# A change to a kernel

A Trainium2 kernel in raw Bass. Each change is traced through the code before it is run; then its result is given, and at the end why.

## The inputs

From the reference program:

~~~python
kernel_name = 'mk_seq_preln_d1_jaxref_r4_a4c478'
~~~

The reference program's inputs, by name, type and shape:

~~~text
L0_attn_x: float32 [1, 4096, 256]
L0_attn_q_w: float32 [256, 256]
L0_attn_q_b: float32 [256]
L0_attn_k_w: float32 [256, 256]
L0_attn_k_b: float32 [256]
L0_attn_v_w: float32 [256, 256]
L0_attn_v_b: float32 [256]
L0_attn_conv_w: float32 [256, 1, 3]
L0_attn_conv_b: float32 [256]
L0_attn_out_w: float32 [256, 256]
L0_attn_out_b: float32 [256]
L0_ffn_fast_b: float32 [16, 16]
L0_ffn_w_fc: float32 [1024, 256]
L0_ffn_w_proj: float32 [256, 1024]
L0_ffn_u: float32 [1024, 16]
L0_ffn_v: float32 [16, 256]
L0_ffn_gate: float32 []
~~~

## The kernel

This version passes the check below. Parts that the changes do not touch are left out, as marked.

~~~python
from contextlib import ExitStack
import concourse.bass as bass
from concourse import mybir
F32 = mybir.dt.float32
F32R = mybir.dt.float32r
BF16 = mybir.dt.bfloat16
ALU = mybir.AluOpType
ACT = mybir.ActivationFunctionType
AX_X = mybir.AxisListType.X
P = 128
BANK = 512
LN_EPS = 1e-5
SCALE_MIN = 1e-5
Q_PART = (0, 0, 1)
K_PART = (0, 1, 0)
HALVES = 2
# ... lines 17 to 20 left out
        self.at = {}
        self.before = {}
        self.count = {}
        self.newest = {}
    def lend(self, key, keep=False):
        bank = min((i for i in self.banks if i not in self.kept),
                   key=lambda i: (self.age(i), self.banks.index(i)))
        k = self.count.get(bank, 0)
        if key[0] != "s":
            self.count[bank] = k + 1
        self.at[key] = (bank, k)
        self.before[key] = self.newest.get(bank, (None, None))[0]
        self.newest[bank] = (key, len(self.at))
        if keep:
            self.kept.add(bank)
    def release(self, key):
        bank = self.at[key][0]
        self.kept.discard(bank)
        self.newest[bank] = (key, len(self.at))
    def age(self, bank):
        return self.newest.get(bank, (None, 0))[1]
def build_layer(nc, x, q_wT, q_b, k_wT, k_b, v_wT, v_b, conv_w, conv_b, o_wT, o_b,
                fast_bT, w_fc, w_proj, uT, v_lr, gate, ident_f, out):
    N, C = x.shape
    NK = N // 2
    D = 16
    H = C // D
    KC = C // P
    F = w_fc.shape[0]
    FT = F // P
    R = uT.shape[0]
    G = 4
    NG = H // G
    CH = BANK
    NCH = N // CH
    QT = CH // P
    NB = NCH * NG
    KT = NK // P
    STEPS = NB * KT
    SPLIT = len(Q_PART) * D
    ROWS = SPLIT + HALVES
    ROW_TILE = 64
    HP = H // 2
    GP = G // 2
    VW = D + 1
    SC = 1024
    NSC = N // SC
    SK = SC // 2
    ST = SC // P
    LEAD = 4
    SLOTS = 4
    RING = 2 * G
    HT = QT // 2
    HN = HT * P
    HC = HP // KC
    AHEAD = 3
    PIECES = 2
    PIECE = CH // PIECES
    SCALE = float(D) ** -0.5
    LAST = NCH - 1
    with ExitStack() as ctx:
        def sb(name, shape, dt=F32):
            return ctx.enter_context(nc.sbuf_tensor(name, shape, dt))
        def lent(name, shape, dt=F32):
            with nc.sbuf_tensor(name, shape, dt) as t:
                return t
        def sem(name):
            return ctx.enter_context(nc.semaphore(name))
        keys = sb("keys", [P, HP, NK], F32R)
        queries = sb("queries", [P, SLOTS, GP, CH], F32R)
        keys_raw, queries_raw = keys[:, :, :].bitcast(F32), queries[:, :, :, :].bitcast(F32)
        xnT = lent("xnT", [P, KC, 1 + N])
        hidden = sb("hidden", [P, HALVES, FT, CH], F32R)
# ... lines 94 to 96 left out
        probs = [ring[:, i * CH:(i + 1) * CH] for i in range(RING)]
# ... lines 98 to 101 left out
        with nc.sbuf_tensor("sel", [P, HALVES, HC, P], F32R) as sel, \
                nc.sbuf_tensor("kpart", [P, HALVES, CH], F32R) as kpart:
# ... lines 104 to 108 left out
        xds = [b.rearrange("p (k n) -> p k n", k=KC) for b in
               (prep[:, 0:KC * SK], prep[:, KC * SK:2 * KC * SK],
                x_slice2[:, 0:KC * SK], x_slice2[:, KC * SK:2 * KC * SK])]
# ... lines 112 to 114 left out
        oT = sb("oT", [P, CH])
# ... lines 116 to 119 left out
        x1 = sb("x1", [P, QT, C])
# ... lines 121 to 133 stand in the diff
        rstd = sb("rstd", [P, NSC * ST])
        shift = sb("shift", [P, NSC * ST])
        half = sb("half", [P, NSC * ST])
        ident = sb("ident", [P, P])
# ... lines 138 to 144 left out
        cw = sb("cw", [P, KC, 3])
        cb = sb("cb", [P, KC])
        fbT = sb("fbT", [R, R])
# ... lines 148 to 154 stand in the diff
        proj_rows = prep[:, 0:F]
        proj_tmp = [prep[:, F:F + BANK], prep[:, F + BANK:F + 2 * BANK]]
# ... lines 157 to 159 left out
        PV_BANK = 2
        pv_bank = banks[PV_BANK]
# ... lines 162 to 172 left out
        s_mrows = sem("s_mrows")
# ... lines 174 to 176 left out
        s_filled = {i: sem(f"s_filled{i}") for i in range(8) if i != PV_BANK}
        s_emptied = {i: sem(f"s_emptied{i}") for i in range(8) if i != PV_BANK}
        s_init = sem("s_init")
# ... lines 180 to 187 left out
        s_taps = sem("s_taps")
        s_conv_pool = sem("s_conv_pool")
# ... lines 190 to 198 left out
        s_mparts = sem("s_mparts")
# ... lines 200 to 202 left out
        s_sums = sem("s_sums")
# ... lines 204 to 207 left out
        s_rows2 = sem("s_rows2")
        s_hidden = sem("s_hidden")
# ... lines 210 to 218 stand in the diff
        turns = [[("turn", s, h, k) for h in range(ST // QT) for k in range(KC)] for s in range(NSC)]
        key_uses = [[("k", s, c) for c in range(KC)] for s in range(NSC)]
        sel_uses = [[("sel", s, hp) for hp in range(HC)] for s in range(NSC)]
# ... lines 222 to 234 stand in the diff
            if i == 0:
                return [("low",)]
# ... lines 237 to 242 left out
        def tail_uses(c, i):
# ... lines 244 to 247 left out
            if i in (5, 6):
# ... lines 249 to 265 stand in the diff
        BLOCK_UNITS = QT * GP * NSC
        PER_STEP = BLOCK_UNITS // KT
        before_loop = BLOCK_UNITS + 3 * PER_STEP
        goal = [before_loop]
        for step in range(STEPS):
# ... lines 271 to 273 left out
        for b in range(NB):
            if b == NB - 1:
                table.banks.extend(LATE_BANKS)
            for kt in range(KT):
# ... lines 278 to 283 left out
                if kt == 2 and b > 0:
# ... lines 285 to 291 stand in the diff
            table.lend(("h", LAST, f))
# ... lines 293 to 295 left out
        for h in range(2):
            table.lend(("back", LAST, h))
# ... lines 298 to 305 stand in the diff
            return NSC + 2 * c + h
        def tensor(e):
            def lend(key):
                i, k = USE[key]
                old = table.before[key]
                if old is None:
                    if i in LATE_BANKS:
                        e.wait_ge(s_max, len(UNITS))
                elif old[0] == "s":
                    e.wait_ge(s_exp, old[1] + 1)
                else:
                    e.wait_ge(s_emptied[i], USE[old][1] + 1)
                return i, banks[i]
# ... lines 319 to 349 left out
            def values_of(s, pair):
                i, bank = lend(("v", s, pair))
                for j in range(2):
                    o, kt = bank[:, j * C:(j + 1) * C], pair * 2 + j
                    for k in range(KC):
                        ins = e.matmul(o, xds[s][:, k, kt * P:(kt + 1) * P], vw[:, k, :], start=(k == 0),
                                       stop=(k == KC - 1))
                ins.then_inc(s_filled[i], 1)
            def queries_of(pair):
                c, hc = pair // KC, pair % KC
                i, bank = lend(("q", pair))
                if pair == 0:
                    e.wait_ge(s_qbs, 2)
                    for k in range(KC):
                        emptied(("turn", 0, 0, k))
                for k in range(KC):
                    ins = e.matmul(bank, qw[:, k, hc * P:(hc + 1) * P], xnT[:, k, 1 + c * CH:1 + (c + 1) * CH],
                                   start=(k == 0), stop=(k == KC - 1))
                ins.then_inc(s_filled[i], 1)
            def max_scores(first, end):
                for u in range(first, end):
# ... lines 371 to 387 left out
                    if j:
                        ins.then_inc(s_unit, 1)
                return end
# ... lines 391 to 397 stand in the diff
                    e.wait_ge(s_mrows, G * 16 * (b + 1))
# ... lines 399 to 401 left out
                e.matmul(bank, keys[rows, b % NG * GP + g // 2, kt * P:(kt + 1) * P],
# ... lines 403 to 409 stand in the diff
                    e.wait_ge(s_exp, G * (step + 1))
                    if step == 0:
# ... lines 412 to 428 stand in the diff
            def weights(i):
# ... lines 430 to 494 left out
            def narrow(c, k, units):
                i = USE["n", c, k][0]
                for f in units:
                    for j in range(HALVES):
                        ins = e.matmul(banks[i], w2[:, f, k * P:(k + 1) * P], hidden[:, j, f, :],
                                       start=(f == 0 and j == 0), stop=(f == FT - 1 and j == HALVES - 1))
                if units[-1] == FT - 1:
                    ins.then_inc(s_filled[i], 1)
            def turn_back(c, h):
                i, bank = lend(("back", c, h))
                for k in range(KC):
                    emptied(("n", c, k))
                for j in range(HT):
                    q = HT * h + j
                    for k in range(KC):
                        ins = e.transpose(bank[:, j * C + k * P:j * C + (k + 1) * P], yT[:, k, q * P:(q + 1) * P],
                                          ident[:, :])
                ins.then_inc(s_filled[i], 1)
            def segment(c, i):
# ... lines 514 to 519 left out
                elif i in (5, 6):
# ... lines 521 to 535 stand in the diff
            queries_of(0)
# ... lines 537 to 551 left out
            for c in range(KC):
                keys_of(2, c)
                early = max_scores(early, early + 4)
            place_keys(2)
            for c in range(KC):
# ... lines 557 to 574 stand in the diff
                for g in range(G):
# ... lines 576 to 598 left out
            for f in range(FT + LATE_LAG):
                if f < FT:
                    widen(LAST, f)
                if f == LATE_LAG - 1:
# ... lines 603 to 613 stand in the diff
                e.wait_ge(s_filled[i], k + 1)
                return i, banks[i]
            def layer_norm_stats(group, tiles, t0):
                for t, tokens in enumerate(tiles):
                    ins = e.bn_stats(stats[:, t0 + t, :], tokens)
# ... lines 619 to 651 left out
            def lower_queries(pair):
                i, k = USE["q", pair]
                hc = pair % KC
                parts = query_parts(pair)
                e.wait_ge(s_qhalf, pair + 1)
                e.scalar_tensor_tensor(out=parts[1], in0=banks[i], scalar=qbs[:, hc:hc + 1],
                                       in1=parts[0].bitcast(F32), op0=ALU.add, op1=ALU.subtract) \
                    .then_inc(s_emptied[i], 1)
# ... lines 660 to 706 left out
            def weights(i):
# ... lines 708 to 713 left out
                        scales_of_fc(f)
# ... lines 715 to 721 stand in the diff
                    scales(FT + c, proj_rows, F, wstats[:, c, :])
            def project(c, h):
                i, bank = filled(("o", c, h))
                tiles = x1[:, HT * h:HT * (h + 1), :]
                group = norm_group(c, h)
                e.wait_ge(s_biased, c + 1)
                j, k = USE["o", c, h]
                e.tensor_tensor(tiles, bank.rearrange("p (t c) -> p t c", t=HT), tiles, ALU.add) \
                    .then_inc(s_emptied[i], 1)
                e.wait_ge(s_emptied[j], k + 1)
                if c == 0 and h == 0:
# ... lines 733 to 739 stand in the diff
                i, bank = filled(("back", c, h))
                tiles = x1[:, HT * h:HT * (h + 1), :]
                e.tensor_tensor(tiles, bank.rearrange("p (t c) -> p t c", t=HT), tiles, ALU.add) \
                    .then_inc(s_emptied[i], 1)
            def segment(c, i):
                if c < 0:
# ... lines 746 to 753 stand in the diff
                e.wait_ge(s_filled[i], k + 1)
# ... lines 755 to 757 left out
            def lower_x2_late(h):
# ... lines 759 to 761 left out
                e.tensor_tensor(xT_lo[:, :, at], banks[i].rearrange("p (k n) -> p k n", k=KC),
# ... lines 763 to 774 stand in the diff
            e.tensor_scalar(qbs[:, :], qb[:, :], SCALE, None, ALU.mult).then_inc(s_qbs, 1)
            e.tensor_scalar(qw[:, :, :], qw[:, :, :], SCALE, None, ALU.mult).then_inc(s_qbs, 1)
# ... lines 777 to 793 left out
            lower_keys(3)
# ... lines 795 to 802 stand in the diff
                if kt == KT - LEAD - 1 and b + 1 < NB:
# ... lines 804 to 809 left out
                    segment(c, i)
# ... lines 811 to 825 stand in the diff
            def filled(key):
                i, k = USE[key]
                e.wait_ge(s_filled[i], k + 1)
                return i, banks[i]
            def normalise_slice(s):
                e.wait_ge(s_norm, 4 * (s + 1))
                for t in range(1, ST, 2):
                    tokens, col = xs[s][:, t, :], s * ST + t
                    e.activation(tokens, tokens, ACT.Identity, bias=shift[:, col:col + 1],
                                 scale=rstd[:, col:col + 1]).then_inc(s_xn_act, 1)
            def turn_slice(s):
                for h in range(ST // QT):
                    for k in range(KC):
# ... lines 839 to 853 stand in the diff
            def copy_keys(s):
# ... lines 855 to 868 left out
            def round_queries(pair):
                i, bank = filled(("q", pair))
                hc = pair % KC
                e.wait_ge(s_qbs, 1)
                if pair > 1:
                    e.wait_ge(*stored(pair - 1))
                e.activation(query_parts(pair)[0], bank, ACT.Identity, bias=qbs[:, hc:hc + 1], scale=1.0) \
                    .then_inc(s_qhalf, 1)
# ... lines 877 to 884 left out
            def place_max(b):
                i, bank = filled(("place", b))
                if b:
# ... lines 888 to 898 stand in the diff
                        for k in range(KC):
                            i, m = USE["turn", n * CH // (ST * C), ST // QT - 1, k]
                            e.wait_ge(s_filled[i], m + 1)
# ... lines 902 to 916 stand in the diff
                    j, bank = filled(("w1", f))
# ... lines 918 to 945 left out
                    .then_inc(s_xT_late, 1)
# ... lines 947 to 966 stand in the diff
                    e.wait_ge(s_scales, 4 * (FT + KC))
                e.activation(yT[:, k, :], bank, ACT.Identity, bias=0.0, scale=wstats[:, k, 0:1]) \
                    .then_inc(s_emptied[i], 1)
            def segment(c, i):
# ... lines 971 to 974 left out
                elif i in (5, 6):
# ... lines 976 to 983 stand in the diff
# ... lines 984 to 987 left out
# ... lines 988 to 1000 stand in the diff
# ... lines 1001 to 1005 left out
# ... lines 1006 to 1012 stand in the diff
                if kt == KT - LEAD + 1 and b + 1 < NB:
                    place_max(b + 1)
                if (b, kt) in query_at:
                    round_queries(query_at[b, kt])
# ... lines 1017 to 1034 stand in the diff
            def norm(group, t0, tiles):
                at = slice(t0, t0 + tiles)
                e.wait_ge(s_aggr, group + 1)
# ... lines 1038 to 1049 left out
            def normalise_slice(s):
                for t in range(0, ST, 2):
# ... lines 1052 to 1065 stand in the diff
            def choose_rows():
# ... lines 1067 to 1071 left out
            def add_value_bias(s):
                for pair in range(SK // P // 2):
# ... lines 1074 to 1079 left out
                    e.tensor_tensor(v, v, vb_all[:, :].rearrange("p (h d) -> p h d", d=D).unsqueeze(1)
                                    .broadcast_to([P, 2, H, D]), ALU.add).then_inc(s_values, 1)
            def split_max(b):
                if b:
# ... lines 1084 to 1094 stand in the diff
                e.tensor_scalar(t2, w, wstat[:, 2:3], None, ALU.is_lt).then_inc(s_tern, 1)
                e.wait_ge(s_tern, done + 2)
# ... lines 1097 to 1109 left out
            def ternary_of_proj(c, h):
                e.wait_ge(s_scales, 4 * (FT + c + 1))
                ternary(6 * FT + 5 * (2 * c + h), proj_rows[:, h * BANK:(h + 1) * BANK], *proj_tmp, wstats[:, c, :],
                        False)
            def weights(i):
                if i == 1:
                    for f in range(AHEAD - 1):
                        ternary_of_fc(f)
                elif 2 <= i < 2 + FT:
# ... lines 1119 to 1126 stand in the diff
                    e.wait_ge(s_late, 5 * 16)
# ... lines 1128 to 1151 left out
            def square(n, key, buf, f):
                i, k = USE[key]
                e.wait_ge(s_emptied[i], k + 1)
                e.tensor_tensor(buf, buf, buf, ALU.mult).then_inc(s_hidden, 1)
                e.wait_ge(s_hidden, 3 * n + 1)
                e.tensor_scalar(hidden[:, 0, f, :], buf, 1.0, 1.0, ALU.mult, ALU.mult).then_inc(s_hidden, 1)
                e.wait_ge(s_hidden, 3 * n + 2)
                e.tensor_tensor(hidden[:, 1, f, :], buf, hidden[:, 0, f, :].bitcast(F32), ALU.subtract) \
                    .then_inc(s_hidden, 1)
            def widen(c, f):
# ... lines 1162 to 1168 stand in the diff
                elif i == 0:
# ... lines 1170 to 1174 left out
                elif 7 <= i < 7 + FT:
# ... lines 1176 to 1188 stand in the diff
            choose_rows()
# ... lines 1190 to 1192 left out
            normalise_slice(2)
# ... lines 1194 to 1208 stand in the diff
                if kt == KT - LEAD - 1 and b + 1 < NB:
                    split_max(b + 1)
                for c, i in segments.get((b, kt), ()):
                    segment(c, i)
# ... lines 1213 to 1218 stand in the diff
            def row_of_all(vec):
# ... lines 1220 to 1234 left out
            def store_queries(pair):
                parts = query_parts(pair)
                e.wait_ge(s_qhalf, pair + 1)
                e.dma_start(q_parts[pair, 0, :, :], parts[0].bitcast(F32)).then_inc(s_qout[pair % 2], 16)
                i, k = USE["q", pair]
                e.wait_ge(s_emptied[i], k + 1)
                e.dma_start(q_parts[pair, 1, :, :], parts[1].bitcast(F32)).then_inc(s_qout[pair % 2], 16)
# ... lines 1242 to 1252 left out
            def place_max(b):
                i, k = USE["place", b]
# ... lines 1255 to 1270 stand in the diff
                    else:
# ... lines 1272 to 1294 left out
            def store(c, h):
                i, k = USE["back", c, h]
                e.wait_ge(s_emptied[i], k + 1)
                e.dma_start(rows(out, c)[:, HT * h:HT * (h + 1), :], x1[:, HT * h:HT * (h + 1), :]).then_inc(s_store, 16)
            def segment(c, i):
                if c < 0:
# ... lines 1301 to 1308 stand in the diff
                             (vw, contraction(v_wT)), (vb_all[:, :], row_of_all(v_b).broadcast_to([P, C])),
# ... lines 1310 to 1313 left out
            for dst, src in ((ob_all[:, :], row_of_all(o_b).broadcast_to([P, C])),
# ... lines 1315 to 1321 stand in the diff
                            keys_raw[at:at + HALVES, HC:HC + 1, :].broadcast_to([HALVES, HC - 1, NK])).then_inc(s_minus, 16)
            store_queries(0)
            load_queries(0)
# ... lines 1325 to 1333 stand in the diff
                    place_max(b + 1)
# ... lines 1335 to 1393 left out
~~~

## The check

Each version is built for the chip and then run in the instruction-level simulator with its race detector on. The run must end, and the outputs must be finite and agree with the reference within bounds. A version can fail by a data race, a semaphore race, a deadlock, NaN or inf, wrong values, a read of memory that it has not written, or a refusal by the build. The simulator fills memory that was never written with NaN and refuses most reads of bytes that still belong to an earlier tile. The race detector takes semaphore waits and drains, with what follows from them, as order. Queue order serves between TensorE's matmuls and transposes, except in the row-tile case below; on another engine it does not order a compute instruction's write after an earlier compute instruction's read, whatever the distance. It also counts as data races, when nothing orders them, two engines on one PSUM bank and 32-partition quadrant, reads included; two matmuls from different row tiles of one tiling mode into one bank and quadrant; and two Pool instructions in which different Q7 cores both read or both write the same 16 partitions, the cores being counted from each operand's start partition. A wait on an engine's compute instruction covers its earlier compute instructions. Most reads of SBUF or PSUM bytes last written under another tensor's name are refused, padding included.

## Change 1, to the kernel above

~~~diff
--- before.py
+++ after.py
@@ -121,13 +121,13 @@
         xs = [b.rearrange("p (t c) -> p t c", t=ST) for b in
               (ring[:, 0:ST * C], ring[:, ST * C:2 * ST * C], x_slice2[:, :], x_slice3[:, :])]
         qw = lent("qw", [P, KC, C])
-        relu = [sb("relu0", [P, BANK]), sb("relu1", [P, BANK])]
+        relu = sb("relu", [P, BANK])
         mrows = sb("mrows", [P, CH])
         kparts1 = (mrows[:, :].bitcast(F32R), ow[:, :, :].rearrange("p k c -> p (k c)").bitcast(F32R))
         maxes = sb("maxes", [P, 2, QT, G, NSC])
         maxs = sb("maxs", [P, QT, G])
-        mparts = sb("mparts", [P, P])
-        mcols = mparts[:, 0:HALVES * QT * G].rearrange("p (r j h t) -> p r j h t", r=2, j=HALVES, h=GP)
+        mparts = sb("mparts", [P, QT, P])
+        mcols = mparts[:, :, :].rearrange("p t (g w) -> p t g w", g=G)
         rden = sb("rden", [P, QT, G])
         stats = sb("stats", [P, NSC * ST, 6])
         meanvar = sb("meanvar", [P, NSC * ST, 2])
@@ -148,7 +148,7 @@
         vlr = sb("vlr", [R, C])
         uTs = x1[0:R, :, :].rearrange("r t c -> r (t c)")
         gcol = sb("gcol", [R, 1])
-        low = vlr
+        low = sb("low", [R, C])
         wstats = sb("wstats", [P, 3, 4])
         fc_rows = [prep[:, i * C:(i + 1) * C] for i in range(AHEAD)]
         fc_tmp = [prep[:, i * C:(i + 1) * C] for i in (AHEAD, AHEAD + 1)]
@@ -210,9 +210,7 @@
         s_w1_hi = sem("s_w1_hi")
         s_xT = sem("s_xT")
         s_xT_late = sem("s_xT_late")
-        s_square_late = sem("s_square_late")
-        s_upper_late = sem("s_upper_late")
-        s_lower_late = sem("s_lower_late")
+        s_hidden_dve = sem("s_hidden_dve")
         RING_BANKS = (0, 1, 3)
         LATE_BANKS = (4, 5, 6, 7)
         table = BankTable(RING_BANKS)
@@ -222,13 +220,13 @@
         value_uses = [[("v", s, pair) for pair in range(SK // P // 2)] for s in range(NSC)]
         prologue = [*turns[0], ("q", 0), *turns[1], *key_uses[0], *sel_uses[0], *turns[2], *key_uses[1],
                     *sel_uses[1], *turns[3], *key_uses[2], *sel_uses[2], *key_uses[3], *sel_uses[3],
-                    *value_uses[0], *value_uses[1], *value_uses[2], ("place", 0), *value_uses[3], ("low",), ("q", 1)]
+                    *value_uses[0], *value_uses[1], *value_uses[2], ("place", 0), *value_uses[3]]
         for key in prologue:
             table.lend(key)
         WEIGHT_SEGS = 2 + FT + KC * 7
-        TAIL_GROUPS = ((0, 1), (2, 3), (), (5, 6), (7, 8), (9, 10), (11, 12), (13, 14), (15,), (16,), (17, 18))
+        TAIL_SEGS = 21
         LATE_LAG = 3
-        STAGE_KT = (3, 6, 9, 12)
+        STAGE_KT = (3, 5, 7, 9, 11, 15)
         QUERY_KT = (1, 4, 7, 10)
         WEIGHT_KT = (0, 3, 5, 8, 11, 14)
         def weight_uses(i):
@@ -249,17 +247,20 @@
                 return [("tx", c, i - 5)]
             if 7 <= i < 7 + FT:
                 return [("h", c, i - 7)]
-            if i in (15, 16):
-                return [("n", c, i - 15)]
-            return [("back", c, i - 17)] if i >= 17 else []
-        query_at = {(p // len(QUERY_KT), QUERY_KT[p % len(QUERY_KT)]): p + 2 for p in range(NB // 2 - 2)}
+            if i in (15, 17):
+                return [("n", c, (i - 15) // 2)]
+            return [("back", c, i - 19)] if i >= 19 else []
+        def free_of(c, i):
+            return ("n", c, (i - 15) // 2) if c >= 0 and i in (16, 18) else None
+        query_at = {(p // len(QUERY_KT), QUERY_KT[p % len(QUERY_KT)]): p + 1 for p in range(NB // 2 - 1)}
         segments = {}
-        pending = [[(-1, i)] for i in range(1, WEIGHT_SEGS)]
+        pending = [(-1, i) for i in range(WEIGHT_SEGS)]
         for b in range(NB):
             for kt in (WEIGHT_KT if b < NG else STAGE_KT):
-                if kt == STAGE_KT[0] and b >= NG and b % NG == 0:
-                    pending = [[(b // NG - 1, i) for i in group] for group in TAIL_GROUPS]
-                segments[b, kt] = pending[0] if pending else []
+                now = []
+                if kt == 3 and b >= NG and b % NG == 0:
+                    now, pending = pending, [(b // NG - 1, i) for i in range(TAIL_SEGS)]
+                segments[b, kt] = now + pending[:1]
                 pending = pending[1:]
         UNITS = [(0, q, gp, s) for s in range(NSC) for q in range(QT) for gp in range(GP)]
         UNITS += [(b, q, gp, s) for b in range(1, NB) for q in range(QT) for gp in range(GP) for s in range(NSC)]
@@ -285,7 +286,9 @@
                     table.lend(("div", b - 1))
                 for c, i in segments.get((b, kt), ()):
                     for key in (tail_uses(c, i) if c >= 0 else weight_uses(i)):
-                        table.lend(key)
+                        table.lend(key, keep=key[0] == "n")
+                    if free_of(c, i):
+                        table.release(free_of(c, i))
         for key in [("div", NB - 1)] + [(what, LAST, h) for what in ("ta", "o", "tx") for h in range(2)]:
             table.lend(key)
         for f in range(FT):
@@ -298,8 +301,6 @@
         USE = table.at
         def query_parts(pair):
             return [queries[:, SLOTS - 1, j, :] if pair == 0 else xT_lo[:, j, :] for j in range(HALVES)]
-        def tap_buf(s, k, i):
-            return probs[4 * (s - 2) + 2 * k + i // 2]
         def stored(pair):
             return s_qout[pair % 2], HALVES * 16 * (pair // 2 + 1)
         def norm_group(c, h):
@@ -391,7 +392,9 @@
             def place_max(b):
                 i, bank = lend(("place", b))
                 e.wait_ge(s_mparts, 2 * (b + 1))
-                e.transpose(bank[:, 0:P], mparts[:, :], ident[:, :]).then_inc(s_filled[i], 1)
+                for q in range(QT):
+                    ins = e.transpose(bank[:, q * P:(q + 1) * P], mparts[:, q, :], ident[:, :])
+                ins.then_inc(s_filled[i], 1)
             def score_tile(b, kt, g):
                 n = (b * KT + kt) * G + g
                 if kt == 0 and g == 0:
@@ -403,7 +406,7 @@
                          queries[rows, b % SLOTS, g // 2, :]).then_inc(s_score, 1)
             def times_v(step, piece):
                 b, kt = divmod(step, KT)
-                whole = kt == 0
+                whole = kt in (0, KT - 1)
                 if whole and piece < PIECES - 1:
                     return
                 if whole or piece == 0:
@@ -412,17 +415,16 @@
                         e.wait_ge(s_values, KT // 2)
                         e.wait_ge(s_pv_zero, 1)
                     elif kt == 0:
-                        e.wait_ge(s_sums, PIECES * b)
+                        e.wait_ge(s_sums, b)
                 cols = slice(piece * PIECE, (piece + 1) * PIECE) if not whole else slice(0, CH)
                 for g in range(G):
                     ins = e.matmul(pv_bank[32 * g:32 * g + VW, cols], values[:, kt, b % NG * G + g, :],
-                                   probs[(G * step + g) % RING][:, cols], start=(kt == 0), stop=(kt == KT - 1),
-                                   skip_group_check=True)
+                                   probs[(G * step + g) % RING][:, cols], start=(kt == 0), stop=(kt == KT - 1))
                 if piece == PIECES - 1:
                     ins.then_inc(s_pv, 1)
             def divide_sums(b):
                 i, bank = lend(("div", b))
-                e.wait_ge(s_sums, PIECES * (b + 1))
+                e.wait_ge(s_sums, b + 1)
                 for q in range(QT):
                     ins = e.transpose(bank[:, q * P:(q + 1) * P], oT[:, q * P:(q + 1) * P], ident[:, :])
                 ins.then_inc(s_filled[i], 1)
@@ -521,15 +523,17 @@
                     turn_x2(c, i - 5)
                 elif 7 <= i < 7 + FT:
                     widen(c, i - 7)
-                elif i in (15, 16):
-                    lend(("n", c, i - 15))
+                elif i in (15, 17):
+                    lend(("n", c, (i - 15) // 2))
                     if i == 15:
                         e.wait_ge(s_hidden, 3 * FT * (c + 1))
                         if c == 0:
                             emptied(("w2t", KC - 1, 1))
-                    narrow(c, i - 15, range(FT))
-                elif i >= 17:
-                    turn_back(c, i - 17)
+                    narrow(c, (i - 15) // 2, range(FT // 2))
+                elif i in (16, 18):
+                    narrow(c, (i - 15) // 2, range(FT // 2, FT))
+                elif i >= 19:
+                    turn_back(c, i - 19)
             early = 0
             turn_half(0, 0)
             turn_half(0, 1)
@@ -557,18 +561,18 @@
                 keys_of(3, c)
                 early = max_scores(early, early + 4)
             place_keys(3)
-            for s in range(3):
+            for s in range(2):
                 for pair in range(2):
                     values_of(s, pair)
                     early = max_scores(early, early + 4)
+            early = max_scores(early, 2 * BLOCK_UNITS)
+            for pair in range(2):
+                values_of(2, pair)
             early = max_scores(early, early + 4)
             place_max(0)
             for pair in range(2):
                 values_of(3, pair)
-                early = max_scores(early, early + 4)
             early = max_scores(early, 2 * before_loop)
-            weights(0)
-            queries_of(1)
             for step in range(STEPS):
                 b, kt = divmod(step, KT)
                 at, end = 2 * goal[step], 2 * goal[step + 1]
@@ -603,11 +607,19 @@
                     for k in range(KC):
                         lend(("n", LAST, k))
                 if f >= LATE_LAG:
-                    e.wait_ge(s_lower_late, f - LATE_LAG + 1)
+                    if late_lane(f - LATE_LAG):
+                        e.wait_ge(s_hidden_dve, late_done(f - LATE_LAG))
+                    else:
+                        e.wait_ge(s_hidden, 3 * FT * LAST + late_done(f - LATE_LAG))
                     for k in range(KC):
                         narrow(LAST, k, [f - LATE_LAG])
             for h in range(2):
                 turn_back(LAST, h)
+        LATE_POOL = (1, 4, 6)
+        def late_lane(f):
+            return f not in LATE_POOL
+        def late_done(f):
+            return 3 * sum(1 for i in range(f + 1) if late_lane(i) == late_lane(f))
         def vector(e):
             def filled(key):
                 i, k = USE[key]
@@ -715,7 +727,7 @@
                 elif i < 2 + FT:
                     scales_of_fc(i - 2 + AHEAD - 1)
                     lower_w1(i - 2)
-                elif (i - 2 - FT) % 7 == 1:
+                elif (i - 2 - FT) % 7 == 0:
                     c = (i - 2 - FT) // 7
                     e.wait_ge(s_wrow[c], 16 * 4)
                     e.wait_ge(s_tern, 6 * (FT - 1))
@@ -733,7 +745,7 @@
                     e.wait_ge(s_xn_act, NSC * ST // 2)
                     e.wait_ge(s_xn_pool, NSC * ST // 2)
                 else:
-                    e.wait_ge(s_rows2, QT * c)
+                    e.wait_ge(s_rows2, QT * c + HT * h)
                 e.wait_ge(s_aggr, group)
                 layer_norm_stats(group, [x1[:, q, :] for q in range(HT * h, HT * (h + 1))], HT * h)
             def add_rows(c, h):
@@ -746,8 +758,8 @@
                     weights(i)
                 elif i in (2, 3):
                     project(c, i - 2)
-                elif i >= 17:
-                    add_rows(c, i - 17)
+                elif i >= 19:
+                    add_rows(c, i - 19)
             def normalise_late(h):
                 e.wait_ge(s_norm, 4 * (norm_group(LAST, h) + 1))
                 i, k = USE["back", LAST - 1, 1]
@@ -763,12 +775,17 @@
                                 xT_hi[:, :, at].bitcast(F32), ALU.subtract).then_inc(s_emptied[i], 1)
             def square_late(f):
                 i, k = USE["h", LAST, f]
+                n = late_done(f) - 3
                 e.wait_ge(s_emptied[i], k + 1)
-                e.tensor_tensor(probs[f], probs[f], probs[f], ALU.mult).then_inc(s_square_late, 1)
-            def lower_late(f):
-                e.wait_ge(s_upper_late, f + 1)
+                if n == 0:
+                    j, k = USE["n", LAST - 1, KC - 1]
+                    e.wait_ge(s_filled[j], k + 1)
+                e.tensor_tensor(probs[f], probs[f], probs[f], ALU.mult).then_inc(s_hidden_dve, 1)
+                e.wait_ge(s_hidden_dve, n + 1)
+                e.tensor_copy(hidden[:, 0, f, :], probs[f]).then_inc(s_hidden_dve, 1)
+                e.wait_ge(s_hidden_dve, n + 2)
                 e.tensor_tensor(hidden[:, 1, f, :], probs[f], hidden[:, 0, f, :].bitcast(F32), ALU.subtract) \
-                    .then_inc(s_lower_late, 1)
+                    .then_inc(s_hidden_dve, 1)
             e.memset(pv_bank, 0.0).then_inc(s_pv_zero, 1)
             stats_of_slice(0)
             e.wait_ge(s_const, 9 * 16)
@@ -795,8 +812,6 @@
             reduce_max(18, BLOCK_UNITS)
             combine_max(0)
             reduce_max(BLOCK_UNITS, before_loop)
-            weights(0)
-            lower_queries(1)
             for step in range(STEPS):
                 b, kt = divmod(step, KT)
                 reduce_max(goal[step], goal[step + 1])
@@ -811,15 +826,12 @@
             divide_sums(NB - 1)
             for h in range(2):
                 project(LAST, h)
-            for h in range(2):
                 normalise_late(h)
             for h in range(2):
                 lower_x2_late(h)
-            for f in range(FT + 1):
-                if f < FT:
+            for f in range(FT):
+                if late_lane(f):
                     square_late(f)
-                if f > 0:
-                    lower_late(f - 1)
             for h in range(2):
                 add_rows(LAST, h)
         def scalar(e):
@@ -839,15 +851,10 @@
                         i, bank = filled(("turn", s, h, k))
                         at = 1 + s * SC + h * BANK
                         e.copy(xnT[:, k, at:at + BANK], bank).then_inc(s_emptied[i], 1)
-            def scale_taps(s):
+            def first_tap(s):
                 for k in range(KC):
-                    for h in range(ST // QT):
-                        i, n = USE["turn", s, h, k]
-                        e.wait_ge(s_emptied[i], n + 1)
-                    tap = [xnT[:, k, s * SC + i:s * SC + i + 2 * SK - 1:2] for i in range(3)]
-                    e.activation(xds[s][:, k, :], tap[1], ACT.Identity, bias=cb[:, k:k + 1], scale=cw[:, k, 1:2])                         .then_inc(s_taps, 1)
-                    for i in (0, 2):
-                        e.activation(tap_buf(s, k, i), tap[i], ACT.Identity, bias=0.0, scale=cw[:, k, i:i + 1])                             .then_inc(s_taps, 1)
+                    e.activation(xds[s][:, k, :], xnT[:, k, s * SC + 1:s * SC + 2 * SK:2], ACT.Identity,
+                                 bias=cb[:, k:k + 1], scale=cw[:, k, 1:2]).then_inc(s_taps, 1)
             def round_keys(s):
                 i, bank = filled(("k", s, 0))
                 e.activation(kpart[:, 0, :], bank, ACT.Identity, bias=kb[:, 0:1], scale=1.0).then_inc(s_khalf, 1)
@@ -888,11 +895,9 @@
                     e.wait_ge(s_mrows, G * 16 * b)
                 else:
                     e.wait_ge(s_kout[NSC - 1], HALVES * 16)
-                e.copy(mrows[0:HALVES * QT * G, 0:P], bank[0:HALVES * QT * G, 0:P]).then_inc(s_emptied[i], 1)
+                e.copy(mrows[:, :], bank).then_inc(s_emptied[i], 1)
             def exponentials(b, kt):
                 for g in range(G):
-                    if b and kt == 1 and g == G // 2:
-                        copy_sums(b - 1, 1)
                     n = (b * KT + kt) * G + g
                     e.wait_ge(s_score, n + 1)
                     if n < RING:
@@ -902,15 +907,14 @@
                     else:
                         e.wait_ge(s_pv, n // G - 1)
                     e.activation(probs[n % RING], banks[USE["s", n][0]], ACT.Exp).then_inc(s_exp, 1)
-            def copy_sums(b, piece):
+            def copy_sums(b):
                 e.wait_ge(s_pv, KT * (b + 1))
                 if b:
                     i, k = USE["div", b - 1]
                     e.wait_ge(s_filled[i], k + 1)
                 else:
                     e.wait_ge(s_kparts, 2 * NSC)
-                cols = slice(piece * PIECE, (piece + 1) * PIECE)
-                e.copy(oT[:, cols], pv_bank[:, cols]).then_inc(s_sums, 1)
+                e.copy(oT[:, :], pv_bank).then_inc(s_sums, 1)
             def weights(i):
                 if 2 <= i < 2 + FT:
                     f = i - 2
@@ -947,20 +951,14 @@
             def widen(c, f):
                 i, bank = filled(("h", c, f))
                 n = FT * c + f
-                if n > 1:
-                    e.wait_ge(s_hidden, 3 * (n - 1))
-                e.activation(relu[f % 2][:, :], bank, ACT.Relu).then_inc(s_emptied[i], 1)
+                if n:
+                    e.wait_ge(s_hidden, 3 * n)
+                e.activation(relu[:, :], bank, ACT.Relu).then_inc(s_emptied[i], 1)
             def widen_late(f):
                 i, bank = filled(("h", LAST, f))
                 if f == 0:
                     e.wait_ge(s_pv, STEPS)
                 e.activation(probs[f], bank, ACT.Relu).then_inc(s_emptied[i], 1)
-            def round_late(f):
-                if f == 0:
-                    i, k = USE["n", LAST - 1, KC - 1]
-                    e.wait_ge(s_filled[i], k + 1)
-                e.wait_ge(s_square_late, f + 1)
-                e.copy(hidden[:, 0, f, :], probs[f]).then_inc(s_upper_late, 1)
             def scale_result(c, k):
                 i, bank = filled(("n", c, k))
                 if c == 0 and k == 0:
@@ -976,8 +974,8 @@
                     turn_x2(c, i - 5)
                 elif 7 <= i < 7 + FT:
                     widen(c, i - 7)
-                elif i in (15, 16):
-                    scale_result(c, i - 15)
+                elif i in (16, 18):
+                    scale_result(c, (i - 15) // 2)
             normalise_slice(0)
             turn_slice(0)
             round_queries(0)
@@ -988,13 +986,13 @@
             copy_keys(0)
             place_keys(0)
             turn_slice(2)
-            scale_taps(2)
+            first_tap(2)
             normalise_slice(3)
             round_keys(1)
             copy_keys(1)
             place_keys(1)
             turn_slice(3)
-            scale_taps(3)
+            first_tap(3)
             round_keys(2)
             copy_keys(2)
             place_keys(2)
@@ -1006,7 +1004,6 @@
             values_of_slice(2)
             place_max(0)
             values_of_slice(3)
-            round_queries(1)
             for step in range(STEPS):
                 b, kt = divmod(step, KT)
                 exponentials(b, kt)
@@ -1017,18 +1014,14 @@
                 for c, i in segments.get((b, kt), ()):
                     segment(c, i)
                 if step > 0 and kt == 0:
-                    copy_sums(b - 1, 0)
-            for piece in range(PIECES):
-                copy_sums(NB - 1, piece)
+                    copy_sums(b - 1)
+            copy_sums(NB - 1)
             for h in range(2):
                 turn_attn(LAST, h)
             for h in range(2):
                 round_x2_late(h)
-            for f in range(FT + 1):
-                if f < FT:
-                    widen_late(f)
-                if f > 0:
-                    round_late(f - 1)
+            for f in range(FT):
+                widen_late(f)
             for k in range(KC):
                 scale_result(LAST, k)
         def gpsimd(e):
@@ -1052,14 +1045,16 @@
                     tokens, col = xs[s][:, t, :], s * ST + t
                     e.tensor_scalar(tokens, tokens, rstd[:, col:col + 1], shift[:, col:col + 1], ALU.mult, ALU.add) \
                         .then_inc(s_xn_pool, 1)
-            def add_taps(s):
+            def outer_taps(s):
                 for k in range(KC):
-                    done = KC * (s - 2) + k
+                    e.wait_ge(s_taps, KC * (s - 2) + k + 1)
+                    done = 2 * (KC * (s - 2) + k)
                     for i in (0, 2):
-                        e.wait_ge(s_taps, 3 * done + 2 + i // 2)
                         if i:
-                            e.wait_ge(s_conv_pool, 2 * done + 1)
-                        e.tensor_tensor(xds[s][:, k, :], xds[s][:, k, :], tap_buf(s, k, i), ALU.add)                             .then_inc(s_conv_pool, 1)
+                            e.wait_ge(s_conv_pool, done + 1)
+                        e.scalar_tensor_tensor(out=xds[s][:, k, :], in0=xnT[:, k, s * SC + i:s * SC + i + 2 * SK - 1:2],
+                                               scalar=cw[:, k, i:i + 1], in1=xds[s][:, k, :], op0=ALU.mult,
+                                               op1=ALU.add).then_inc(s_conv_pool, 1)
             def lower_keys(s):
                 e.wait_ge(s_kparts, 2 * s + 1)
                 e.tensor_tensor(kparts1[1], oT[:, :], kparts1[0].bitcast(F32), ALU.subtract).then_inc(s_kparts, 1)
@@ -1084,11 +1079,11 @@
                     i, k = USE["place", b - 1]
                     e.wait_ge(s_filled[i], k + 1)
                 e.wait_ge(s_combined, b + 1)
-                whole = maxs[:, :, :].rearrange("p t (h r) -> p r h t", r=2)
-                e.tensor_scalar(mcols[:, :, 0, :, :].bitcast(F32R), whole, 1.0, 1.0, ALU.mult, ALU.mult) \
+                e.tensor_scalar(mcols[:, :, :, 0].bitcast(F32R), maxs[:, :, :], 1.0, 1.0, ALU.mult, ALU.mult) \
                     .then_inc(s_mparts, 1)
                 e.wait_ge(s_mparts, 2 * b + 1)
-                e.tensor_tensor(mcols[:, :, 1, :, :], whole, mcols[:, :, 0, :, :], ALU.subtract).then_inc(s_mparts, 1)
+                e.tensor_tensor(mcols[:, :, :, 1], maxs[:, :, :], mcols[:, :, :, 0], ALU.subtract) \
+                    .then_inc(s_mparts, 1)
             def ternary(done, w, t1, t2, wstat, scaled):
                 e.tensor_scalar(t1, w, wstat[:, 1:2], None, ALU.is_gt).then_inc(s_tern, 1)
                 e.wait_ge(s_tern, done + 1)
@@ -1119,8 +1114,8 @@
                     ternary_of_fc(i - 2 + AHEAD - 1)
                 elif i >= 2 + FT:
                     c, at = divmod(i - 2 - FT, 7)
-                    if at in (1, 2):
-                        ternary_of_proj(c, at - 1)
+                    if at in (0, 3):
+                        ternary_of_proj(c, at // 3)
             def add_out_bias(c):
                 e.wait_ge(s_xload, 16 * (c + 1))
                 if c == 0:
@@ -1162,7 +1157,7 @@
                 if f == 0:
                     i, k = USE["n", c - 1, KC - 1] if c else USE["q", NB // 2 - 1]
                     e.wait_ge(s_filled[i], k + 1)
-                square(FT * c + f, ("h", c, f), relu[f % 2][:, :], f)
+                square(FT * c + f, ("h", c, f), relu[:, :], f)
             def segment(c, i):
                 if c < 0:
                     weights(i)
@@ -1176,13 +1171,12 @@
                     widen(c, i - 7)
             e.memset(half[:, :], -0.5).then_inc(s_init, 1)
             e.memset(xnT[:, :, 0:1], 0.0).then_inc(s_init, 1)
-            e.memset(mparts[:, :], 0.0).then_inc(s_init, 1)
+            e.memset(mparts[:, :, :], 0.0).then_inc(s_init, 1)
             e.memset(values[:, :, :, D:VW], 1.0).then_inc(s_init, 1)
-            e.memset(sel[:, :, :, :].bitcast(F32), 0.0).then_inc(s_init, 1)
-            e.wait_ge(s_init, 5)
             for half_rows in range(2):
                 at = ROW_TILE * half_rows + 32
                 e.memset(keys_raw[at:at + 32, HC, :], -1.0).then_inc(s_init, 1)
+            e.memset(sel[:, :, :, :].bitcast(F32), 0.0).then_inc(s_init, 1)
             e.wait_ge(s_init, 7)
             norm_of_slice(0)
             normalise_slice(0)
@@ -1194,15 +1188,15 @@
             norm_of_slice(3)
             normalise_slice(3)
             lower_keys(0)
-            add_taps(2)
+            outer_taps(2)
             lower_keys(1)
-            add_taps(3)
+            outer_taps(3)
             lower_keys(2)
             lower_keys(3)
             add_value_bias(0)
             add_value_bias(1)
+            split_max(0)
             add_value_bias(2)
-            split_max(0)
             add_value_bias(3)
             for step in range(STEPS):
                 b, kt = divmod(step, KT)
@@ -1213,6 +1207,10 @@
             add_out_bias(LAST)
             for h in range(2):
                 norm_of_chunk(LAST, h)
+            i, k = USE["n", LAST - 1, KC - 1]
+            e.wait_ge(s_filled[i], k + 1)
+            for n, f in enumerate(LATE_POOL):
+                square(FT * LAST + n, ("h", LAST, f), probs[f], f)
         def sync(e):
             def contraction(matrix):
                 return matrix.rearrange("(k p) c -> p k c", p=P)
@@ -1255,16 +1253,14 @@
                 e.wait_ge(s_emptied[i], k + 1)
                 if b >= SLOTS:
                     e.wait_ge(s_score, G * KT * (b - SLOTS + 1))
-                for r in range(2):
-                    for j in range(HALVES):
-                        at = ROW_TILE * r + SPLIT + j
-                        n = GP * QT * (HALVES * r + j)
-                        e.dma_start(queries_raw[at:at + 1, b % SLOTS, :, :].rearrange("r h (t n) -> r (h t) n", t=QT),
-                                    mrows[n:n + GP * QT, 0:P]).then_inc(s_mrows, 16)
+                for g in range(G):
+                    at = ROW_TILE * (g % 2) + SPLIT
+                    e.dma_start(queries_raw[at:at + HALVES, b % SLOTS, g // 2, :], mrows[32 * g:32 * g + HALVES, :]) \
+                        .then_inc(s_mrows, 16)
             def load_fc(f):
                 if f < FT:
                     if f < AHEAD:
-                        for s in (0, 1):
+                        for s in (2, 3):
                             for pair in range(SK // P // 2):
                                 i, k = USE["v", s, pair]
                                 e.wait_ge(s_filled[i], k + 1)
@@ -1301,8 +1297,8 @@
                     weights(i)
                 elif i == 0:
                     load_x1(c)
-                elif i >= 17:
-                    store(c, i - 17)
+                elif i >= 19:
+                    store(c, i - 19)
             load_slice(0)
             for dst, src in ((ident[:, :], ident_f), (cw[:, :, :], contraction(conv_w)), (cb[:, :], conv_b),
                              (kw, contraction(k_wT)), (kb[:, :], k_b),
@@ -1315,7 +1311,7 @@
                              (fbT[:, :], fast_bT), (vlr[:, :], v_lr), (uTs, uT),
                              (gcol[:, :], row_of_all(gate).broadcast_to([R, 1]))):
                 e.dma_start(dst, src).then_inc(s_late, 16)
-            e.wait_ge(s_init, 7)
+            e.wait_ge(s_init, 6)
             for r in range(2):
                 at = ROW_TILE * r + SPLIT
                 e.dma_start(keys_raw[at:at + HALVES, HC + 1:HP, :],
@@ -1325,9 +1321,7 @@
             for s in range(NSC):
                 keys_of_slice(s)
             e.dma_start(ow[:, :, :], contraction(o_wT)).then_inc(s_ow, 16)
-            weights(0)
             place_max(0)
-            store_queries(1)
             for step in range(STEPS):
                 b, kt = divmod(step, KT)
                 if kt == KT - LEAD + 1 and b + 1 < NB:
~~~

### Trace

1. The diff, hunk by hunk.
   - Buffers: `relu` goes from two tiles to one; `mparts` goes from [P,P] to [P,QT,P] and `mcols` is regrouped; `low` gets its own tensor instead of aliasing `vlr`.
   - Semaphores: the three `*_late` semaphores become `s_hidden_dve`.
   - Schedule: ("low",) and ("q",1) leave the prologue; `TAIL_SEGS = 21` and a six-entry `STAGE_KT` come in; `keep`/`release` apply to the "n" banks; `query_at` uses p+1; `tap_buf` goes.
   - TensorE: `place_max` makes QT transposes; `times_v` is whole at kt 0 and KT-1, with `skip_group_check` dropped; `s_sums` counts one per block; narrow splits into halves; the late narrow waits on two semaphores.
   - VectorE: weights timing, the `s_rows2` wait, segment indices and `square_late` change; `lower_late` goes.
   - ScalarE: `scale_taps` becomes `first_tap`; `place_max` copies the full bank; `copy_sums` is whole; `widen` uses one `relu`; `round_late` goes.
   - Pool: `outer_taps`, `split_max`, the proj timing, the memset order and the late squares change.
   - Sync: `place_max` DMAs, the `load_fc` wait, the store indices and `s_init` 6 change; the early `weights(0)` and query 1 calls go.

2. Space. With C = 256, `relu` gives back 2048 bytes per partition. `mparts` adds 1536 and `low` adds 1024, so growth is 512 bytes. The total cannot be formed from the printed lines, and the growth is small.

3. Segment counts. FT = 8 and KC = 2, so `WEIGHT_SEGS = 2 + 8 + 14 = 24`. `NG` is 4 blocks and `WEIGHT_KT` has 6 entries, giving 24 places, so weights 0..23 all fit. The 21 tail segments take 21 of the next 24 places. Indices 0..20 end at `turn_back(c, 1)` for i = 20. TensorE, VectorE and Sync use the same `i >= 19`, so the counts agree.

4. Bank retention. A `lend(("n", c, k))` at i = 15 keeps the bank, and `release` comes at i = 16. Is a ring bank ever missing? There are three banks and only one is kept at a time (15/16, then 17/18), so two remain. That closes.

5. `place_max`. `split_max` writes `mcols[:, t, g, 0]` and `[..., 1]`, which are columns 32g and 32g+1 of `mparts[:, q, :]`. After the transpose these are rows 32g, 32g+1 with tokens in columns q*128. `mrows[32 * g:32 * g + HALVES, :]` takes those rows, four DMAs of 16, which matches `G * 16 * (b + 1)`. The remaining columns are zeroed by the memset, and Pool waits `s_init` 7 first. The layout is right.

6. `times_v`. At kt 0 one whole matmul per g runs with start. The middle steps run two pieces of 256 columns, and kt 15 is whole with stop. `copy_sums(b)` waits `KT * (b + 1)` and reads the whole bank. The next block's kt 0 waits `s_sums >= b`, and one increment per block supplies it. Order holds. Whether the check accepts the pieces without `skip_group_check` is not shown.

7. Late MLP. `LATE_POOL = (1, 4, 6)` gives `late_done` for Pool values 3, 6, 9 and for VectorE 3..15. `square(FT * LAST + n, ...)` waits `3 * n + 1` over the earlier total, consistent with `3 * FT * LAST + late_done`. In `square_late`, multiply, copy and subtract are each separated by a `s_hidden_dve` wait. The names are defined before the closures are run. This part holds.

8. `load_fc` now waits for the value matmuls of slices 2 and 3, while `prep` holds `xds[0]` and `xds[1]`. Are slices 0 and 1 finished? Their matmuls are earlier on TensorE, and a wait on an engine's compute instruction covers its earlier compute instructions, so the overwrite is ordered.

9. ScalarE taps. The order is `turn_slice(2)` then `first_tap(2)`. `turn_slice` issues `e.copy(xnT[:, k, at:at + BANK], bank).then_inc(s_emptied[i], 1)` for h = 0, 1 and k = 0, 1. For s = 2 these write xnT columns 2049..2560 and 2561..3072. `first_tap(2)` then issues `e.activation(xds[s][:, k, :], xnT[:, k, s * SC + 1:s * SC + 2 * SK:2], ...)`, reading columns 2049, 2051, ... up to 3071 of the same k. Does anything order this read after the copies? The removed lines `e.wait_ge(s_emptied[i], n + 1)`, looped over h for each k, did exactly that. `first_tap` has no wait of any kind, and the k = 1 read of the h = 1 copy is likewise bare. `filled` inside `turn_slice` waits on TensorE before each copy, which at most orders things before that copy. The last copy (h = 1, k = 1) has no wait following it before either read.

10. Does queue order supply it? Between compute instructions the check grants queue order only for TensorE's matmuls and transposes, except in the row-tile case, and otherwise takes waits and drains, with what follows from them. The Trainium skill's VectorE page states that the pipeline drain does not make a same-engine read after write safe, and notes stale reads for a ScalarE accumulator output used by the next instruction. So the h = 1 copies of slice 2 and the `first_tap(2)` reads touch the same SBUF bytes with nothing between. The k = 1 copy is the immediate case. `turn_slice(3)` with `first_tap(3)` repeats it at columns 3073..4096.

11. `outer_taps` on Pool. It waits `s_taps >= KC * (s - 2) + k + 1`, an increment of the activation, which covers the earlier ScalarE copies. Both additions are separated by `s_conv_pool`. Its operands are SBUF only and start at partition 0. That one is ordered.

12. Pool memsets. The removed `e.wait_ge(s_init, 5)` stood before the `keys_raw[at:at + 32, HC, :]` memsets. Now the `values` memset over 128 partitions directly precedes one starting at partition 32. Counted from the operand start, cores 0 and 1 write partitions 32..63, while in the `values` memset cores 2 and 3 write them. With the sel memset following unwaited, the mix occurs again. Under the check's Pool rule this is a second unordered pair, and it comes at the very start. The sync wait on 6 itself is sufficient for the keys memsets, which are instructions 5 and 6.

13. Weighing. Steps 3 to 8 and 11 close. Step 12 gives a Pool write conflict at the start on every schedule. Step 9 gives an unordered write and read of `xnT` on ScalarE. Both rest on removed waits and belong to the same class. The group check in step 6 is a lesser possibility of a failure. The forecast is a data race, met in the prologue.

Verdict before the run: it fails with a data race (chance of passing: 4 in 100).

### Result

The version was refused by the build.

~~~text
ValueError: I-25424: Engine Pool is invalid for TensorScalarPtr instruction. Must be DVE. A scalar_tensor_tensor runs only on the Vector engine (DVE), and the compiler refuses the program. Use nc.vector.scalar_tensor_tensor
  line 1353, in build_layer: @block.gpsimd
  line 1355, in _: gpsimd(e)
  line 1191, in gpsimd: outer_taps(2)
  line 1055, in outer_taps: e.scalar_tensor_tensor(out=xds[s][:, k, :], in0=xnT[:, k, s * SC + i:s * SC + i + 2 * SK - 1:2],
~~~

## Trying a fix

The build stops at `outer_taps(2)`: the change made `outer_taps` issue `e.scalar_tensor_tensor` inside `gpsimd(e)`, and the message allows that instruction only on the Vector engine. No other printed Pool line uses it. Pool needs the same product and sum in permitted instructions. `tensor_scalar` now multiplies into `probs[4 * (s - 2) + 2 * k + i // 2]`, a new semaphore orders the result, and `tensor_tensor` adds it. `s_conv_pool` keeps two counts per k, and Pool keeps the work, so Vector's order is untouched. Behind the refusal stand the removed waits of steps 9 and 12. `first_tap` regains its waits on the `xnT` copies; Pool waits for `s_init` 4 before the `keys_raw` memsets and 6 before the `sel` memset.

~~~diff
--- before.py
+++ after.py
@@ -212,4 +212,5 @@
         s_xT_late = sem("s_xT_late")
         s_hidden_dve = sem("s_hidden_dve")
+        s_outer = sem("s_outer")
         RING_BANKS = (0, 1, 3)
         LATE_BANKS = (4, 5, 6, 7)
@@ -854,4 +855,7 @@
             def first_tap(s):
                 for k in range(KC):
+                    for h in range(ST // QT):
+                        i, n = USE["turn", s, h, k]
+                        e.wait_ge(s_emptied[i], n + 1)
                     e.activation(xds[s][:, k, :], xnT[:, k, s * SC + 1:s * SC + 2 * SK:2], ACT.Identity,
                                  bias=cb[:, k:k + 1], scale=cw[:, k, 1:2]).then_inc(s_taps, 1)
@@ -1051,9 +1055,11 @@
                     done = 2 * (KC * (s - 2) + k)
                     for i in (0, 2):
+                        scaled = probs[4 * (s - 2) + 2 * k + i // 2]
+                        e.tensor_scalar(scaled, xnT[:, k, s * SC + i:s * SC + i + 2 * SK - 1:2],
+                                        cw[:, k, i:i + 1], None, ALU.mult).then_inc(s_outer, 1)
+                        e.wait_ge(s_outer, done + i // 2 + 1)
                         if i:
                             e.wait_ge(s_conv_pool, done + 1)
-                        e.scalar_tensor_tensor(out=xds[s][:, k, :], in0=xnT[:, k, s * SC + i:s * SC + i + 2 * SK - 1:2],
-                                               scalar=cw[:, k, i:i + 1], in1=xds[s][:, k, :], op0=ALU.mult,
-                                               op1=ALU.add).then_inc(s_conv_pool, 1)
+                        e.tensor_tensor(xds[s][:, k, :], xds[s][:, k, :], scaled, ALU.add).then_inc(s_conv_pool, 1)
             def lower_keys(s):
                 e.wait_ge(s_kparts, 2 * s + 1)
@@ -1174,7 +1180,9 @@
             e.memset(mparts[:, :, :], 0.0).then_inc(s_init, 1)
             e.memset(values[:, :, :, D:VW], 1.0).then_inc(s_init, 1)
+            e.wait_ge(s_init, 4)
             for half_rows in range(2):
                 at = ROW_TILE * half_rows + 32
                 e.memset(keys_raw[at:at + 32, HC, :], -1.0).then_inc(s_init, 1)
+            e.wait_ge(s_init, 6)
             e.memset(sel[:, :, :, :].bitcast(F32), 0.0).then_inc(s_init, 1)
             e.wait_ge(s_init, 7)
~~~

Pool now issues only forms it already uses. `s_taps` places its scratch writes after the transposes that read slices 0 and 1, and the eight scratch tiles are never reused among the taps. One semaphore is added where three became one, and no space is added. The restored waits close both prologue races. Remaining risks are the group check on the half-bank `times_v` pieces, the moved `ternary_of_proj` calls and left-out waits that may not suit the new schedule. Chance of passing: 57 in 100.

The patched version passed the check.

The pass confirms that the two permitted Pool instructions cure the refusal; the patched version was not run on a chip. The fused multiply-add is given up: each outer tap takes two instructions, scratch in `probs` and a wait on `s_outer`. ScalarE could scale the outer taps instead, as the removed `scale_taps` did. The waits in `first_tap` and on `s_init` went in together with it, so no run shows that either is needed.

## Why change 1 failed

The deciding rule comes from the message: a fused `scalar_tensor_tensor` is a Vector instruction, and the build rejects it on Pool before any order or value is examined. Before the change, `scale_taps` on ScalarE did the multiplying, and `add_taps` gave Pool only `e.tensor_tensor(..., ALU.add)`, a form that it also issues in `add_value_bias`. The waits on `s_emptied` and `s_init` bear on ordering and have no part in this message.

On a chip. The build refuses this version, so no program exists and nothing reaches a chip.

The trace in hindsight. Step 11 went wrong. It visited `outer_taps`, checked its semaphores, and wrote that its operands are SBUF only and start at partition 0. It never asked whether Pool may issue the instruction at all. In the kernel before the change, the printed Pool code uses `tensor_tensor`, `tensor_scalar` and `memset`, while `lower_queries`, under `def vector(e)`, uses `scalar_tensor_tensor`. That contrast was a cue; the rule itself comes from the message.

Steps 9, 10 and 12 name ordering faults that this build never reached. The patched version has waits at both places, so its pass does not show what would happen without them. In step 9, `first_tap` does lack the removed waits. Step 10 leans on a narrower case than its own: the stale ScalarE case on that page is an accumulator output used as the next `scale`, not a plain tensor.

Step 12 takes `values` to cover 128 partitions and compares it with `keys_raw` starting at 32. By start-relative counting, cores 0 and 1 write partitions 32..63 in the latter, and cores 2 and 3 write them in the former, so the pair is plausible.

A refusal by the build precedes any race, so even sound races could not be met first. Step 13 is therefore wrong to count step 11 as closed and to forecast a data race; besides that it allowed only for the group check of step 6. The patched version keeps the `times_v` pieces without `skip_group_check`, and it passed, so that doubt is settled.

To carry over. When a change fuses operations or moves one to another engine, check that this engine accepts the instruction form before checking its waits; here `scalar_tensor_tensor` on Pool was refused by the build.
